# A change to a kernel

A Trainium2 kernel in raw Bass. Each change is traced through the code before it is run; then its result is given, and at the end why.

## The inputs

From the reference program:

~~~python
kernel_name = 'mk_adj_resnorm_d2_adj_128_08a8eb'
_drawn_inputs = setup_inputs
def setup_inputs(seed: int = 0):
    np.random.seed(seed)
    _w = jnp.asarray
    def _rec_inputs():
        import jax
        import jax.numpy as jnp
        _gk = jax.random.key(seed)
        x = -0.000929 + 1 * jax.random.normal(jax.random.fold_in(_gk, 1), (2708, 128), jnp.float32)
        _w = (1.0 + jnp.arange(2708, dtype=jnp.float32)) ** -0.5
        _w = _w / _w.mean()
        _pij = jnp.clip(0.00590842 * _w[:, None] * _w[None, :], 0.0, 1.0)
        _a = jax.random.uniform(jax.random.fold_in(_gk, 2), (2708, 2708)) < _pij
        _af = _a.astype(jnp.float32)
        adj = _af
        return x, adj
    x, adj = _rec_inputs()
    def _L0_gnn_setup():
        import jax, jax.numpy as jnp
        import numpy as np
        N, D = (8192, 128)
        EDGE_PROB = 0.005
        COS_EPS = 1e-08
        key = jax.random.key(seed)
        kx, ka = jax.random.split(key)
        x = jax.random.normal(kx, (N, D), dtype=jnp.float32)
        adj = (jax.random.uniform(ka, (N, N)) < EDGE_PROB).astype(jnp.float32)
        return {'t': jnp.float32(0.0), 'x': x, 'adj': adj, 'alpha': jnp.float32(0.5), 'beta': jnp.float32(1.0)}
    _L0_gnn_all = _L0_gnn_setup()
    _L0_gnn_in = {k: v for k, v in _L0_gnn_all.items() if k in ('t', 'alpha', 'beta', )}
    del _L0_gnn_all
    def _L1_gnn_setup():
        import jax, jax.numpy as jnp
        import numpy as np
        N_NODE = 4096
        N_FEA_IN = 128
        N_FEA_OUT = 128
        key = jax.random.key(seed)
        k_x, k_a, k_w, k_att = jax.random.split(key, 4)
        stdv_w = 1.0 / np.sqrt(N_FEA_OUT)
        stdv_a = 1.0 / np.sqrt(2 * N_FEA_OUT)
        X = jax.random.normal(k_x, (N_NODE, N_FEA_IN), dtype=jnp.float32)
        A = jax.random.uniform(k_a, (N_NODE, N_NODE), dtype=jnp.float32)
        W = jax.random.uniform(k_w, (N_FEA_IN, N_FEA_OUT), minval=-stdv_w, maxval=stdv_w, dtype=jnp.float32)
        a = jax.random.uniform(k_att, (1, 2 * N_FEA_OUT), minval=-stdv_a, maxval=stdv_a, dtype=jnp.float32)
        return {'X': X, 'A': A, 'W': W, 'a': a}
    _L1_gnn_all = _L1_gnn_setup()
    _L1_gnn_in = {k: v for k, v in _L1_gnn_all.items() if k in ('W', 'a', )}
    del _L1_gnn_all
    return {
        "x": x,
        "adj": adj,
        "L0_gnn_t": _L0_gnn_in["t"],
        "L0_gnn_alpha": _L0_gnn_in["alpha"],
        "L0_gnn_beta": _L0_gnn_in["beta"],
        "L1_gnn_W": _L1_gnn_in["W"],
        "L1_gnn_a": _L1_gnn_in["a"],
    }
def setup_inputs(seed=0):
    import zlib
    import numpy as np
    out = dict(_drawn_inputs(seed))
    spreads = {}
    factors = {}
    for name, (base, spread) in spreads.items():
        noise = np.random.default_rng([zlib.crc32(name.encode()), seed]).standard_normal(out[name].shape)
        drawn = base * np.exp(spread * noise) if base else spread * noise
        out[name] = jnp.asarray(drawn.astype(out[name].dtype))
    for name, factor in factors.items():
        out[name] = (out[name] * factor).astype(out[name].dtype)
    return out
~~~

## The kernel

This version passes the check below. Parts that the changes do not touch are left out, as marked.

~~~python
from contextlib import ExitStack
import concourse.bass as bass
from concourse import mybir
P = 128
N = 2708
T = 22
NP = T * P
D = 128
LAST = N - (T - 1) * P
CH = [(c * 452, min(452, N - c * 452)) for c in range(6)]
NC = len(CH)
GRP = [(g * 4, min(4, T - g * 4)) for g in range(6)]
SL = [(0, 6), (6, 6), (12, 6), (18, 4)]
UNITS = [(jt, c) for jt in range(T) for c in range(NC)]
NU = len(UNITS)
XS = 1024.0
SLOPE = 0.01
R1N = 11286
DEG = 456
EARLY = 11
# ... lines 21 to 30 stand in the diff
COS_EPS = 1e-8
ALU = mybir.AluOpType
ACT = mybir.ActivationFunctionType
AX = mybir.AxisListType
F32 = mybir.dt.float32
# ... lines 36 to 38 left out
I32 = mybir.dt.int32
class Waiting:
    def __init__(self, eng):
        self.eng = eng
        self.met = {}
    def wait_ge(self, sem, value):
        if value > self.met.get(id(sem), 0):
            self.met[id(sem)] = value
            self.eng.wait_ge(sem, value)
    def covered(self):
        return dict(self.met)
    def only(self, met):
        self.met = dict(met)
class Chain:
    def __init__(self, sem):
        self.sem = sem
        self.n = 0
    def step(self, ins):
        self.n += 1
        ins.then_inc(self.sem, 1)
        return self.n
def rows_of(t):
    return P if t < T - 1 else LAST
def adj_resnorm2_kernel(nc, x, adjT, alpha, beta, W, a, rowk, out):
    with ExitStack() as ctx:
        def sb(name, shape, dt=F32):
            return ctx.enter_context(nc.sbuf_tensor(name, shape, dt))
        def sem(name):
            return ctx.enter_context(nc.semaphore(name))
        AT = sb("AT", [P, T, N], BF16)
        R1 = sb("R1", [P, R1N])
        X = sb("X", [P, NP])
        AO = sb("AO", [P, NP])
        XN = sb("XN", [P, NP])
        Wt = sb("Wt", [P, D])
        ident = sb("ident", [P, P])
        ac = sb("ac", [P, 2])[:, :]
        sm = sb("sm", [P, 22])
        st = sb("st", [P, 13, T])
        flag = sb("flag", [1, 1], I32)
        ln = sb("ln", [P, 2, 12])
        ring = sb("ring", [P, 6, RW])
        hb = ring[:, 0:HB, 0:D]
        U = sb("U", [P, P], BF16)
        ones = sb("ones", [P, 1], BF16)
        rec = sb("rec", [P, T, 2])
        idx = sb("idx", [P, 4, T], U32)
        mk = sb("mk", [P, T])
# ... lines 87 to 94 stand in the diff
        X3 = X[:, :].rearrange("p (t d) -> p t d", t=T)
        AO3 = AO[:, :].rearrange("p (t d) -> p t d", t=T)
        xh = AO[:, 0:NP // 2].bitcast(BF16).rearrange("p (t d) -> p t d", t=T)
        xl = AO[:, NP // 2:NP].bitcast(BF16).rearrange("p (t d) -> p t d", t=T)
        Mb = R1[:, 0:NP]
        AOT = R1[:, NP:2 * NP]
        ES = R1[:, 2 * NP:3 * NP]
        Fp = [R1[:, 3 * NP + q * RW:3 * NP + (q + 1) * RW].bitcast(BF16) for q in range(6)]
        xnh = XN[:, 0:NP // 2].bitcast(FP16)
        xnl = XN[:, NP // 2:NP].bitcast(FP16)
        xp = R1[:, 3 * NP:4 * NP].bitcast(FP16).rearrange("p (t c d) -> p t c d", t=T, c=2)
        xd3 = R1[:, 0:NP].rearrange("p (t d) -> p t d", t=T)
        XWs = XN[:, :].rearrange("p (t d) -> p t d", t=T)
        srows = XN[0:2, :]
        rb = R1[:, 0:NP]
        cb = X[:, :]
        XWn = R1[:, NP:NP + T * (D + 1)].rearrange("p (t d) -> p t d", t=T)
        x1T = [R1[:, q * 512:(q + 1) * 512] for q in range(2)]
# ... lines 113 to 132 stand in the diff
        xpY = R1[:, 2 * NP:3 * NP].bitcast(FP16).rearrange("p (t c d) -> p t c d", t=T, c=2)
        bcol, sig, eal, mone = sm[:, 0:1], sm[:, 1:2], sm[:, 2:3], sm[:, 3:4]
        braw, araw = sm[:, 4:5], sm[:, 5:6]
        half, mhalf = sm[:, 7:8], sm[:, 8:9]
        tiny, ref, is0 = sm[:, 9:10], sm[:, 10:11], sm[:, 11:12]
        onec, colsum = sm[:, 15:16], is0
        pm, top = sm[:, 16:17], sm[0:1, 17:18]
# ... lines 140 to 145 stand in the diff
        xx = AO3
        s_x, s_w = sem("s_x"), sem("s_w")
        s_AT = [sem(f"s_AT{i}") for i in range(T)]
        s_ATd, s_x1d, s_sd, s_rb, s_cb = (sem(n) for n in ("s_ATd", "s_x1d", "s_sd", "s_rb", "s_cb"))
        s_rscat, s_perm, s_cscat, s_cs, s_XWs = (sem(n) for n in ("s_rscat", "s_perm", "s_cscat", "s_cs", "s_XWs"))
        s_Yd, s_x1back = sem("s_Yd"), sem("s_x1back")
        s_Yg = [sem(f"s_Yg{i}") for i in range(4)]
        s_out = [sem(f"s_out{i}") for i in range(HB)]
        s_const, s_norm, s_xlrest = sem("s_const"), sem("s_norm"), sem("s_xlrest")
        s_square, s_colsum, s_xnh, s_xh, s_ealpha = (
            sem(n) for n in ("s_square", "s_colsum", "s_xnh", "s_xh", "s_ealpha"))
        s_sq, s_xn, s_xnl, s_xlfirst, s_pm, s_flag = (
            sem(n) for n in ("s_sq", "s_xn", "s_xnl", "s_xlfirst", "s_pm", "s_flag"))
        s_colmm, s_xnT, s_scale = sem("s_colmm"), sem("s_xnT"), sem("s_scale")
        s_dve, s_dve2, s_top, s_up, s_bcol = (sem(n) for n in ("s_dve", "s_dve2", "s_top", "s_up", "s_bcol"))
        s_logit, s_z, s_exp, s_low, s_esum, s_gather, s_deg, s_degmax, s_aotA, s_aotD = (
            sem(n) for n in ("s_logit", "s_z", "s_exp", "s_low", "s_esum", "s_gather", "s_deg", "s_degmax",
                             "s_aotA", "s_aotD"))
        s_maxl, s_maxz, s_maxT, s_maxo, s_zraw = (sem(n) for n in ("s_maxl", "s_maxz", "s_maxT", "s_maxo", "s_zraw"))
        s_pad, s_xp, s_rs, s_rsum, s_aoT, s_ao = (sem(n) for n in ("s_pad", "s_xp", "s_rs", "s_rsum", "s_aoT", "s_ao"))
        s_spread, s_tail, s_rstd, s_x1 = sem("s_spread"), sem("s_tail"), sem("s_rstd"), sem("s_x1")
        s_x1T, s_x1Tc, s_xwT, s_xwTc, s_xw, s_xwc, s_sc, s_scc = (
            sem(n) for n in ("s_x1T", "s_x1Tc", "s_xwT", "s_xwTc", "s_xw", "s_xwc", "s_sc", "s_scc"))
        s_gset, s_recset, s_rkset, s_tie, s_less, s_diag, s_rowsum, s_rkmm, s_settle, s_idx3 = (
            sem(n) for n in ("s_gset", "s_recset", "s_rkset", "s_tie", "s_less", "s_diag", "s_rowsum", "s_rkmm",
                             "s_settle", "s_idx3"))
        s_scolset, s_refmm, s_refs, s_wexp, s_w3, s_blocks = (
            sem(n) for n in ("s_scolset", "s_refmm", "s_refs", "s_wexp", "s_w3", "s_blocks"))
        s_cdiag, s_cball, s_cbc, s_mask, s_win, s_winmm, s_zt, s_eexp, s_zm, s_ehi, s_E, s_tabh, s_tab = (
# ... lines 175 to 182 stand in the diff
        ATd = nc.dram_tensor("ATd", (NP, N), BF16, kind="Internal").ap()
        x1d = nc.dram_tensor("x1d", (NP, D), F32, kind="Internal").ap()
        sd = nc.dram_tensor("sd", (2, NP), F32, kind="Internal").ap()
        XWd = nc.dram_tensor("XWd", (NP, D + 1), F32, kind="Internal").ap()
        RKd = nc.dram_tensor("RKd", (NP, 2), F32, kind="Internal").ap()
        Yd = nc.dram_tensor("Yd", (NP, D), F32, kind="Internal").ap()
        Yv = Yd.rearrange("(t p) d -> p t d", p=P)
        V, S, G, TE = nc.vector, nc.scalar, nc.gpsimd, nc.tensor
        CONST, ID_OK, PC_OK = 13, 2, 4
        SMALL = [(Wt[:, :], W), (ac, a), (kc[:, :], rowk),
                 (braw, beta.broadcast_to([P, 1])), (araw, alpha.broadcast_to([P, 1]))]
# ... lines 194 to 196 left out
        for g, (t0, nb) in enumerate(GRP):
# ... lines 198 to 202 left out
        SETTLE = [5, 5, 5, 7, 5, 5, 7]
        def less_count(n):
            return n + 1 - (n >= T - 1) - (n >= 2 * T - 1)
        def settled(kind, g):
            return sum(SETTLE[:kind * 4 + g + 1])
# ... lines 208 to 215 left out
        SUMMED = len(blocks_at)
        def z_of(u):
            return tZ[u % NZ][:, 0:CH[UNITS[u][1]][1]]
        def l_of(u):
            return tL[u % NL][:, 0:CH[UNITS[u][1]][1]]
        NV = NU // 2
# ... lines 222 to 263 left out
        def _(eng):
            gp = Waiting(eng)
# ... lines 266 to 269 left out
            G.affine_select(out=ident[:, :], in_=ident[:, :], compare_op=ALU.not_equal, fill=1.0,
                            base=0, pattern=[[-1, P]], channel_multiplier=1).then_inc(s_const, 1)
# ... lines 272 to 280 left out
            G.affine_select(out=U[:, :], in_=U[:, :], compare_op=ALU.is_gt, fill=0.0,
                            base=0, pattern=[[-1, P]], channel_multiplier=1).then_inc(s_const, 1)
# ... lines 283 to 294 left out
            def attention(shifted):
# ... lines 296 to 299 left out
                for u, (jt, c) in enumerate(UNITS):
                    rows, (c0, w) = rows_of(jt), CH[c]
                    z, ES_ = ring[0:rows, u % 6, 0:w], ES[0:rows, c0:c0 + w]
                    if c == 0 and jt == T - 1:
                        gp.wait_ge(s_degmax, 1)
                        G.tensor_tensor(dis, dis, mhalf.broadcast_to([P, T]), ALU.pow)
                    gp.wait_ge(s_exp, 2 * u + 1)
# ... lines 307 to 313 left out
            gp.wait_ge(s_flag, 1)
            beta_large = eng.value_load(flag[0:1, 0:1], min_val=0, max_val=1)
            met = gp.covered()
# ... lines 317 to 322 left out
            gp.wait_ge(s_aotA, 3)
            gp.wait_ge(s_aotD, 3)
            gp.wait_ge(s_esum, NU)
            G.memset(AOT[:, N:NP], 0.0).then_inc(s_pad, 1)
            G.memset(hb[:, 0:2, :], 0.0).then_inc(s_pad, 1)
            for it in range(T):
                m, s = rows_of(it), it % 2
                gp.wait_ge(s_tail, TAIL * it + 7)
                G.tensor_tensor(ln[0:m, s, 9:10], ln[0:m, s, 8:9], mhalf[0:m, :], ALU.pow).then_inc(s_rstd, 1)
            gp.wait_ge(s_x1, T + 1)
            G.memset(onesf, 1.0).then_inc(s_gset, 1)
            G.memset(rs4, 0.0).then_inc(s_gset, 1)
            G.memset(selr, 0.0).then_inc(s_gset, 1)
            gp.wait_ge(s_gset, 3)
            G.memset(selr[0:1, :], 1.0).then_inc(s_gset, 1)
            gp.wait_ge(s_gset, 4)
# ... lines 339 to 345 stand in the diff
                for t in range(t0, t0 + nt):
                    G.indirect_dma_start(out=RKd, out_offset=bass.IndirectOffsetOnAxis(ap=idx[:, 1, t:t + 1], axis=0),
                                         in_=rec[:, t, :], in_offset=None).then_inc(s_rscat, 16)
            gp.wait_ge(s_rscat, 16 * T)
            G.dma_start(rec[:, :, :], RKd.rearrange("(t p) c -> p t c", p=P)).then_inc(s_perm, 16)
            gp.wait_ge(s_perm, 16)
            gp.wait_ge(s_spread, T)
            gp.wait_ge(s_ATd, 32)
            G.tensor_copy(idx[:, 3, :], rec[:, :, 0].bitcast(U32)).then_inc(s_idx3, 1)
            gp.wait_ge(s_idx3, 1)
# ... lines 356 to 362 left out
            gp.wait_ge(s_scolset, 1)
            for g, (t0, nt, _) in enumerate(PARTS[1]):
                gp.wait_ge(s_settle, settled(1, g))
                for t in range(t0, t0 + nt):
                    G.indirect_dma_start(out=XWd, out_offset=bass.IndirectOffsetOnAxis(ap=idx[:, 2, t:t + 1], axis=0),
                                         in_=XWn[:, t, :], in_offset=None).then_inc(s_cscat, 16)
                    if g < 2 and t % 2 and fetched < T:
                        fetch(fetched)
                        fetched += 1
                for _ in range(2 if g < 2 else 0):
                    if fetched < T:
                        fetch(fetched)
                        fetched += 1
# ... lines 376 to 387 stand in the diff
                for t in range(t0, t0 + nt):
                    G.indirect_dma_start(out=Ys[:, t, :], out_offset=None, in_=Yd,
                                         in_offset=bass.IndirectOffsetOnAxis(ap=idx[:, 3, t:t + 1], axis=0)
                                         ).then_inc(s_Yg[g], 16)
            for it in range(T):
                m, s = rows_of(it), it % 2
                gp.wait_ge(s_tail1, 5 * it + 5)
                G.tensor_tensor(ln[0:m, s, 9:10], ln[0:m, s, 8:9], mhalf[0:m, :], ALU.pow).then_inc(s_rstd1, 1)
        @block.scalar
        def _(eng):
            eng.add_instruction(mybir.InstLoadActFuncSet(act_func_set_id=LN_EXP_SET, engine=mybir.EngineType.Activation,
# ... lines 399 to 401 left out
            for t0, nt in ((0, 11), (11, 11)):
                S.activation(xx[:, t0:t0 + nt, :], X3[:, t0:t0 + nt, :], ACT.Square).then_inc(s_square, 1)
            av.wait_ge(s_colmm, 1)
            S.activation(colsum, PSALL[:, 4, 0:1], ACT.Copy).then_inc(s_colsum, 1)
            for g, (t0, nb) in enumerate(GRP):
                av.wait_ge(s_xnT, g + 1)
                S.activation(xnh[:, t0 * P:(t0 + nb) * P], PSALL[:, g % 2, 0:nb * P], ACT.Copy).then_inc(s_xnh, 1)
            S.activation(xh, X3, ACT.Copy).then_inc(s_xh, 1)
            av.wait_ge(s_w, W_IN)
            S.activation(eal, araw, ACT.Exp, scale=-1.0).then_inc(s_ealpha, 1)
            def attention(shifted):
                for u, (jt, c) in enumerate(UNITS):
# ... lines 414 to 416 left out
                    if shifted:
                        S.activation(z, z, ACT.Exp).then_inc(s_exp, 1)
                    else:
                        av.wait_ge(s_bcol, 1)
                        S.activation(z, z, ACT.Exp, scale=bcol[0:rows, :]).then_inc(s_exp, 1)
# ... lines 422 to 431 left out
                for c in range(0, NC, 2):
                    c0, w = CH[c]
# ... lines 434 to 440 left out
            met = av.covered()
# ... lines 442 to 447 left out
            def xw_part(part, g):
                t0, nb = GRP[g]
                w = nb * P
                if part == "rows":
# ... lines 452 to 454 left out
                    S.activation(x1T[g % 2][:, 0:w], PSALL[:, 4, 0:w], ACT.Copy).then_inc(s_x1Tc, 1)
                elif part == "products":
                    av.wait_ge(s_xwT, g + 1)
                    S.activation(XWT[g % 2][:, 0:w], PSALL[:, 5, 0:w], ACT.Copy).then_inc(s_xwTc, 1)
# ... lines 459 to 461 left out
                else:
                    av.wait_ge(s_sc, g + 1)
                    S.activation(srows[:, t0 * P:t0 * P + w], PSALL[0:2, 7, 0:w], ACT.Copy).then_inc(s_scc, 1)
# ... lines 465 to 468 left out
            S.dma_start(srow.unsqueeze(2), sd[1:2, :].rearrange("o (t p u) -> (o p) t u", p=P, u=1),
                        allow_slow_non_contiguous=True).then_inc(s_rb, 16)
# ... lines 471 to 473 left out
            for kind in range(2):
                for lt in range(T):
                    end = min((lt + 1) * P, N)
                    rows = end - lt * P
                    if end < N:
                        av.wait_ge(s_less, less_count(n))
                        av.wait_ge(s_rkset, 1 + 5 * kind)
                        av.wait_ge(s_rowsum, rowsums)
                        S.activation(Cb[3][0:rows, end:N], Cb[n % 3][0:rows, end:N], ACT.Copy,
                                     accum_out=racc["rc"[kind]][0:rows, 0, lt:lt + 1]).then_inc(s_rowsum, 1)
                        rowsums += 1
                    n += 1
                    if kind == 1 and lt == REFS:
                        av.wait_ge(s_refs, 7)
                        S.activation(wu, wu, ACT.Exp).then_inc(s_wexp, 1)
# ... lines 489 to 546 stand in the diff
            for g in range(1, len(GRP), 2):
                t0, nb = GRP[g]
                av.wait_ge(s_YTT, g + 1)
                av.wait_ge(s_YTd, 3)
                S.activation(Y3[:, t0:t0 + nb, :], PSALL[:, g % 2, 0:nb * P].rearrange("p (b d) -> p b d", b=nb),
                             ACT.Copy).then_inc(s_Y3a, 1)
        @block.vector
        def _(eng):
            dv = Waiting(eng)
            own = Chain(s_dve)
            def scale_of(n, source, factor, up, down):
                dv.wait_ge(s_scale, 2 * n + 1)
                k = own.step(V.tensor_reduce(top, source[0], AX.X, ALU.max))
                dv.wait_ge(own.sem, k)
# ... lines 561 to 563 left out
                dv.wait_ge(own.sem, k)
                V.reciprocal(up, down).then_inc(s_up, 1)
            for h, (t0, nt) in enumerate(((0, 11), (11, 11))):
                dv.wait_ge(s_square, h + 1)
                V.tensor_reduce(sq[:, t0:t0 + nt], xx[:, t0:t0 + nt, :], AX.X, ALU.add).then_inc(s_sq, 1)
# ... lines 569 to 573 left out
            def split_low(g):
# ... lines 575 to 577 left out
                V.tensor_tensor(xnl[:, sl], PSALL[:, g % 2, 0:nb * P], xnh[:, sl], ALU.subtract).then_inc(s_xnl, 1)
# ... lines 579 to 627 left out
            def attention(shifted):
# ... lines 629 to 669 left out
                for c in range(1, NC, 2):
                    c0, w = CH[c]
# ... lines 672 to 678 left out
            met = dv.covered()
# ... lines 680 to 685 left out
            own = Chain(s_dve2)
# ... lines 687 to 788 left out
            def settle(kind, g):
# ... lines 790 to 793 left out
                at = settled(kind, g) - SETTLE[4 * kind + g]
# ... lines 795 to 814 left out
            def references():
                dv.wait_ge(s_perm, 16)
                dv.wait_ge(s_gset, 4)
                V.tensor_copy(rsrt, rec[:, :, 1]).then_inc(s_refs, 1)
                copies = rs4[:, 0:126].rearrange("p (k c) -> p k c", k=3)
                V.tensor_copy(copies[:, :, 0:21], rec[:, 1:T, 1].unsqueeze(1).broadcast_to([P, 3, T - 1])).then_inc(s_refs, 1)
                V.tensor_copy(copies[:, :, 21:42],
                              rec[:, 0:T - 1, 1].unsqueeze(1).broadcast_to([P, 3, T - 1])).then_inc(s_refs, 1)
# ... lines 823 to 825 left out
                V.tensor_tensor(wl, rsrt, PSALL[:, 1, 0:T], ALU.subtract).then_inc(s_refs, 1)
# ... lines 827 to 829 left out
                dv.wait_ge(s_gset, 5)
                n = 0
                for q in range(3):
                    for src, start in ((wu[:, 1:T], P + 42 * q), (wl[:, 0:T - 1], 21 + 42 * q)):
# ... lines 834 to 836 left out
                        V.tensor_tensor(W3[1][:, cols], src, W3[0][:, cols], ALU.subtract).then_inc(s_w3, 1)
# ... lines 838 to 845 left out
            V.tensor_copy(XWn[:, :, D], scol).then_inc(s_scolset, 1)
            rank_start(1)
            for lt in range(T):
                rank_step(1, lt)
                if lt == REFS:
# ... lines 851 to 857 stand in the diff
            V.tensor_tensor(zt3, ident[:, :].unsqueeze(1).broadcast_to([P, T, P]),
                            cs.unsqueeze(2).broadcast_to([P, T, P]), ALU.mult).then_inc(s_cdiag, 1)
            for g, (t0, nb) in enumerate(GRP):
                dv.wait_ge(s_cball, g + 1)
                V.tensor_copy(cb[:, t0 * P:(t0 + nb) * P], PSALL[:, 6 + g % 2, 0:nb * P]).then_inc(s_cbc, 1)
            dv.wait_ge(s_cbc, 6)
            dv.wait_ge(s_refs, 7)
            V.tensor_scalar(mk[:, :], cb3[:, :, 0], ref, 0.0, ALU.add, ALU.is_gt).then_inc(s_mask, 1)
            V.tensor_scalar(low[:, 0:T - 1], cb3[:, 0:T - 1, P - 1], is0, 0.0, ALU.add, ALU.is_le).then_inc(s_mask, 1)
            V.tensor_scalar(low[:, T - 1:T], cb3[:, T - 1:T, LAST - 1], is0, 0.0, ALU.add, ALU.is_le).then_inc(s_mask, 1)
            dv.wait_ge(s_mask, 3)
            V.tensor_scalar(low, low, is_l, None, ALU.mult).then_inc(s_mask, 1)
            dv.wait_ge(s_mask, 4)
            V.scalar_tensor_tensor(mk[:, :], mk[:, :], is_u, low, ALU.mult, ALU.add).then_inc(s_mask, 1)
# ... lines 872 to 970 stand in the diff
            V.memset(orow, 1.0).then_inc(s_orow, 1)
            dv.wait_ge(s_YTa, 3)
            dv.wait_ge(s_YTd, 3)
            dv.wait_ge(s_ypad, 1)
            dv.wait_ge(s_orow, 1)
            for g in range(0, len(GRP), 2):
                t0, nb = GRP[g]
# ... lines 978 to 982 left out
            dv.wait_ge(s_dve2, k)
            V.scalar_tensor_tensor(pm, up_y, -1.0, down_y, ALU.mult, ALU.max).then_inc(s_pm, 1)
            scale_of(1, (PSALL[0:1, 2, 0:P], PSALL[:, 2, 0:1]), 1.0, up_y, down_y)
            dv.wait_ge(s_up, 2)
            for g, (t0, nt) in enumerate(SL):
                dv.wait_ge(s_Yg[g], 16 * nt)
                at = 12 + 2 * g
                split2(Ys[:, t0:t0 + nt, :], xpY[:, t0:t0 + nt], up_y, at + 1)
            def out_rows(it):
# ... lines 992 to 994 left out
                V.tensor_scalar(h, h, ln[0:m, s, 6:7], ln[0:m, s, 9:10], ALU.subtract, ALU.mult).then_inc(s_fin, 1)
            for it in range(T):
# ... lines 997 to 1002 left out
                V.tensor_reduce(h, PSALL[0:m, it % 6, 0:2 * D].rearrange("p (c d) -> p d c", c=2), AX.X,
                                ALU.add).then_inc(s_tail1, 1)
# ... lines 1005 to 1012 left out
        def _(eng):
# ... lines 1014 to 1095 left out
            met = pe.covered()
# ... lines 1097 to 1170 left out
            def rank_step(kind, lt):
# ... lines 1172 to 1178 left out
                pe.wait_ge(s_less, less_count(n))
# ... lines 1180 to 1185 left out
                m.then_inc(s_rkmm, 1)
            def references():
                pe.wait_ge(s_refs, 3)
                pe.wait_ge(s_settle, settled(0, 3))
                TE.transpose(PSALL[:, 0, 0:P], rs4, ident[:, :]).then_inc(s_refmm, 1)
                TE.matmul(PSALL[:, 1, 0:T], selr, rsrt, start=True, stop=True).then_inc(s_refmm, 1)
            def block_sums(t):
                pe.wait_ge(s_w3, 12)
                pe.wait_ge(s_wexp, 2)
                pe.wait_ge(s_refs, 6)
                pe.wait_ge(s_settle, settled(1, 0))
                pe.wait_ge(s_AT[t], 32)
                for c, (c0, w) in enumerate(CH):
                    if c == 5:
                        pe.wait_ge(s_settle, settled(1, 0))
                    for q in range(2):
                        m = TE.matmul(PSALL[:, c, 0:w], W3[q][:, t * P:(t + 1) * P], AT[:, t, c0:c0 + w],
                                      start=(t == 0 and q == 0), stop=(t == T - 1 and q == 1))
                    m.then_inc(s_blocks, 1)
            for lt in range(T):
                rank_step(0, lt)
            for lt in range(T):
                rank_step(1, lt)
                if lt == REFS:
# ... lines 1210 to 1221 stand in the diff
                          start=True, stop=True).then_inc(s_cball, 1)
            for t in range(MID, MID + 3):
                block_sums(t)
            pe.wait_ge(s_mask, 5)
            pe.wait_ge(s_cbc, 6)
            TE.matmul(PSALL[0:1, 6, 0:T], n_below, mk[:, :], start=True, stop=True).then_inc(s_winmm, 1)
            TE.matmul(PSALL[0:1, 7, 0:T], n_above, mk[:, :], start=True, stop=True).then_inc(s_winmm, 1)
            for t in range(MID + 3, T):
# ... lines 1230 to 1252 stand in the diff
                                          start=False, stop=False)
                for b, c0, w in pair:
                    TE.matmul(PSALL[:, b, 0:1], U[0:1, :], ones[0:1, :], start=False, stop=True).then_inc(s_num, 1)
            for v in range(NV + LAG):
                if v < NV:
                    num(v)
# ... lines 1259 to 1265 stand in the diff
            pe.wait_ge(s_YTa, 3)
            pe.wait_ge(s_YTd, 3)
            pe.wait_ge(s_ypad, 1)
            for g, (t0, nb) in enumerate(GRP):
                if g >= 2 and g % 2 == 0:
# ... lines 1271 to 1273 left out
                for q in range(nb):
                    m = TE.transpose(PSALL[:, g % 2, q * P:(q + 1) * P], YT[:, (t0 + q) * P:(t0 + q + 1) * P],
# ... lines 1276 to 1293 left out
def kernel(x, adj, L0_gnn_t, L0_gnn_alpha, L0_gnn_beta, L1_gnn_W, L1_gnn_a):
# ... lines 1295 to 1301 left out
    at = np.zeros((NP, N), adj.dtype)
# ... lines 1303 to 1319 left out
~~~

## The check

Each version is built for the chip and then run in the instruction-level simulator with its race detector on. The run must end, and the outputs must be finite and agree with the reference within bounds. A version can fail by a data race, a semaphore race, a deadlock, NaN or inf, wrong values, a read of memory that it has not written, or a refusal by the build. The simulator fills memory that was never written with NaN and refuses most reads of bytes that still belong to an earlier tile. The race detector takes semaphore waits and drains, with what follows from them, as order. Queue order serves between TensorE's matmuls and transposes, except in the row-tile case below; on another engine it does not order a compute instruction's write after an earlier compute instruction's read, whatever the distance. It also counts as data races, when nothing orders them, two engines on one PSUM bank and 32-partition quadrant, reads included; two matmuls from different row tiles of one tiling mode into one bank and quadrant; and two Pool instructions in which different Q7 cores both read or both write the same 16 partitions, the cores being counted from each operand's start partition. A wait on an engine's compute instruction covers its earlier compute instructions. Most reads of SBUF or PSUM bytes last written under another tensor's name are refused, padding included.

## Change 1, to the kernel above

~~~diff
--- before.py
+++ after.py
@@ -21,10 +21,11 @@
 HB = 5
 RW = 452
 LN_EXP_SET = 6
-WN = 4
+WN = 3
+DENB = 3 * ((T + WN - 1) // WN)
+EMPTY = -2.0 ** 30
 MID, REFS = 13, 5
 TINY = 2.0 ** -64
-LNZ = -40.0
 WMAX = 80.0
 BETA_PLAIN = 16.0
 LN_EPS = 1e-5
@@ -87,8 +88,8 @@
         mk2 = ring[:, 5, 256:256 + T]
         kc = sb("kc", [P, 6])
         is_u, is_l, tab_part, e_part, n_above, n_below = (kc[:, q:q + 1] for q in range(6))
-        win = sb("win", [1, 4 * T], I32)
-        winf = ring[0:1, 5, 0:4 * T]
+        win = sb("win", [1, 5 * T], I32)
+        winf = ring[0:1, 5, 0:6 * T]
         racc = {w: ring[:, 4, o:o + 2 * T].rearrange("p (q t) -> p q t", q=2) for w, o in (("r", 0), ("c", 64))}
         tie = ring[:, 3, 0:P].bitcast(BF16).rearrange("p (q j) -> p q j", q=2)
         PSALL = ctx.enter_context(nc.psum_tensor("PSALL", [P, 8, 512], F32))
@@ -113,20 +114,27 @@
         XWT = [R1[:, 1024 + q * 512:1024 + (q + 1) * 512] for q in range(2)]
         Cb = [R1[:, 5654 + q * 1408:5654 + (q + 1) * 1408].bitcast(BF16) for q in range(4)]
         W3 = [XN[:, q * 1408:(q + 1) * 1408].bitcast(BF16) for q in range(2)]
-        zt = R1[:, 2 * NP:3 * NP]
-        zt3 = zt.rearrange("p (t j) -> p t j", t=T)
+        DEN0 = N
+        NDEN = T + 2 * WN
+        den_f = R1[:, DEN0:DEN0 + T * P]
+        den_f3 = den_f.rearrange("p (t j) -> p t j", t=T)
+        den_b = R1[:, DEN0:DEN0 + NDEN * P].bitcast(BF16).rearrange("p (t c j) -> p t c j", t=NDEN, c=2)
+        zt = den_f
+        zt3 = den_f3
+        RB1 = DEN0 + NDEN * P
+        rb01 = R1[:, RB1:RB1 + N]
+        emptied = R1[:, RB1:RB1 + T * D // 2].bitcast(BF16)
+        tab = R1[:, RB1 + N:RB1 + N + N // 2].bitcast(BF16)
+        fw = R1[:, RB1 + N + N // 2:RB1 + N + N // 2 + WN * P]
+        fw3 = fw.rearrange("p (t j) -> p t j", t=WN)
+        rest = RB1 + N + N // 2 + WN * P
+        EX = AO[:, 1408:2816].bitcast(BF16)
+        Ehi = ring[:, :, :].rearrange("p s w -> p (s w)")[:, 0:1408].bitcast(BF16)
         cb3 = cb.rearrange("p (t j) -> p t j", t=T)
-        den_f = [R1[:, NP:2 * NP], R1[:, 2 * NP:3 * NP]]
-        den_b = [v.bitcast(BF16).rearrange("p (t c j) -> p t c j", t=T, c=2) for v in den_f]
-        fw = R1[:, 3 * NP:3 * NP + WN * P]
-        fw3 = fw.rearrange("p (t j) -> p t j", t=WN)
-        tab = R1[:, 3 * NP + WN * P:3 * NP + WN * P + N // 2].bitcast(BF16)
-        Ehi, EX = (AO[:, q * 1408:(q + 1) * 1408].bitcast(BF16) for q in range(2))
-        rest = 3 * NP + WN * P + N // 2
-        spare = [AO[:, q * RW:(q + 1) * RW] for q in range(3)]
-        slots = [ring[:, q, :] for q in range(6)] + [R1[:, rest + q * RW:rest + (q + 1) * RW] for q in range(2)] + spare
-        NZ, NL = 7, 4
-        tL, tZ = slots[3:3 + NL], slots[0:3] + slots[3 + NL:]
+        slots = [ring[:, 5, :], R1[:, rest:rest + RW]] + [AO[:, q * RW:(q + 1) * RW] for q in range(3)]
+        slots += [ring[:, q, :] for q in range(5)]
+        NZ, NL = 7, 3
+        tL, tZ = slots[0:NL], slots[NL:]
         YT = R1[:, 0:NP]
         Y3 = R1[:, NP:2 * NP].rearrange("p (t d) -> p t d", t=T)
         Ys = XWs
@@ -140,6 +148,8 @@
         up_x, down_x, up_y, down_y = (sm[:, q:q + 1] for q in range(18, 22))
         sq, nrm, rn, deg, dis, rs, rrs, scol, srow, cs, rsrt, wu, wl = (st[:, i, :] for i in range(13))
         onesf, rs4, selr = (ring[:, q, 0:P] for q in range(3))
+        onesb = ring[:, 3, 2 * P:2 * P + P // 2].bitcast(BF16)
+        c99, c01, isempty = rs, rrs, dis
         orow = ring[0:1, 5, 0:P]
         base = sq
         low = mk2[:, 0:T]
@@ -175,8 +185,9 @@
             sem(n) for n in ("s_cdiag", "s_cball", "s_cbc", "s_mask", "s_win", "s_winmm", "s_zt", "s_eexp", "s_zm",
                              "s_ehi", "s_E", "s_tabh", "s_tab"))
         s_denz, s_dene, s_denb = sem("s_denz"), sem("s_dene"), sem("s_denb")
-        s_num, s_ln, s_zi, s_leaky, s_sub, s_att1, s_guard, s_y = (
-            sem(n) for n in ("s_num", "s_ln", "s_zi", "s_leaky", "s_sub", "s_att1", "s_guard", "s_y"))
+        s_num, s_ln, s_z1, s_sub, s_att1, s_y = (sem(n) for n in ("s_num", "s_ln", "s_z1", "s_sub", "s_att1", "s_y"))
+        s_empty, s_emptymm, s_rbm, s_rb01, s_c99, s_winset = (
+            sem(n) for n in ("s_empty", "s_emptymm", "s_rbm", "s_rb01", "s_c99", "s_winset"))
         s_ypad, s_YTa, s_YTd, s_orow, s_YTT, s_Y3d, s_Y3a, s_yp = (
             sem(n) for n in ("s_ypad", "s_YTa", "s_YTd", "s_orow", "s_YTT", "s_Y3d", "s_Y3a", "s_yp"))
         s_H, s_tail1, s_rstd1, s_fin = sem("s_H"), sem("s_tail1"), sem("s_rstd1"), sem("s_fin")
@@ -339,7 +350,8 @@
             gp.wait_ge(s_sd, 16)
             gp.wait_ge(s_scc, 6)
             G.memset(XN[:, :], 0.0).then_inc(s_gset, 1)
-            gp.wait_ge(s_gset, 5)
+            G.memset(onesb, 1.0).then_inc(s_gset, 1)
+            gp.wait_ge(s_gset, 6)
             gp.wait_ge(s_recset, 2)
             for g, (t0, nt, _) in enumerate(PARTS[0]):
                 gp.wait_ge(s_settle, settled(0, g))
@@ -376,12 +388,8 @@
             gp.wait_ge(s_cs, 16)
             for t in range(fetched, T):
                 fetch(t)
-            for u in range(NU):
-                gp.wait_ge(s_ln, u + 1)
-                gp.wait_ge(s_leaky, u + 1)
-                G.tensor_tensor(z_of(u), z_of(u), l_of(u), ALU.subtract).then_inc(s_sub, 1)
             gp.wait_ge(s_y, NU)
-            gp.wait_ge(s_guard, NU)
+            gp.wait_ge(s_sub, NU)
             G.memset(YT[:, N:NP], 0.0).then_inc(s_ypad, 1)
             gp.wait_ge(s_Yd, 32)
             for g, (t0, nt) in enumerate(SL):
@@ -489,58 +497,46 @@
                         S.activation(wl, wl, ACT.Exp, scale=SLOPE).then_inc(s_wexp, 1)
             av.wait_ge(s_zt, 2)
             S.activation(zt, zt, ACT.Exp).then_inc(s_eexp, 1)
-            def den_exp(jt):
-                s = jt % 2
-                av.wait_ge(s_win, 6)
-                wide = eng.value_load(win[0:1, 3 * T + jt:3 * T + jt + 1], min_val=0, max_val=1)
-                av.wait_ge(s_denz, 2 * (jt + 1))
+            reg = {}
+            def den_exp(jt, wide):
+                if not wide:
+                    av.wait_ge(s_win, 8)
+                    reg["wide"] = eng.value_load(win[0:1, 3 * T + jt:3 * T + jt + 1], min_val=0, max_val=1)
                 met = av.covered()
-                with eng.If(wide == 0):
-                    S.activation(fw, fw, ACT.Exp).then_inc(s_dene, 1)
+                with eng.If(reg["wide"] == wide):
+                    av.wait_ge(s_denz, 2 * (jt + 1))
+                    part = den_f if wide else fw
+                    S.activation(part, part, ACT.Exp).then_inc(s_dene, 1)
                 av.only(met)
-                with eng.Else():
-                    S.activation(den_f[s], den_f[s], ACT.Exp).then_inc(s_dene, 1)
-                av.only(met)
-            def scores(u):
-                jt, c = UNITS[u]
-                c0, w = CH[c]
-                av.wait_ge(s_rb, 32)
-                av.wait_ge(s_cs, 16)
-                if u < NZ:
-                    av.wait_ge(s_blocks, 6 * T)
-                    av.wait_ge(s_E, 1)
-                else:
-                    av.wait_ge(s_y, u - NZ + 1)
-                S.activation(z_of(u), rb[:, c0:c0 + w], ACT.Identity, bias=cs[:, jt:jt + 1]).then_inc(s_zi, 1)
-            den_exp(0)
+            den_exp(0, 0)
             av.wait_ge(s_zm, 1)
-            av.wait_ge(s_x1d, 16)
             S.activation(Ehi, zt, ACT.Copy).then_inc(s_ehi, 1)
+            den_exp(0, 1)
             for c, (c0, w) in enumerate(CH):
                 av.wait_ge(s_blocks, 6 * (T - 1) + c + 1)
+                av.wait_ge(s_rb01, 1)
                 S.activation(tab[:, c0:c0 + w], PSALL[:, c, 0:w], ACT.Copy).then_inc(s_tabh, 1)
-            for u in range(2):
-                scores(u)
             for v in range(NV):
                 jt, cp = v // 3, v % 3
                 for u in (2 * v, 2 * v + 1):
                     av.wait_ge(s_num, u + 1)
                     if u < NL:
                         av.wait_ge(s_E, 1)
+                        av.wait_ge(s_winset, 2)
                     else:
-                        av.wait_ge(s_guard, u - NL + 1)
+                        av.wait_ge(s_sub, u - NL + 1)
                     av.wait_ge(s_const, CONST)
                     S.activation(l_of(u), PSALL[:, 6 + u % 2, 0:CH[UNITS[u][1]][1]], ACT.Ln, bias=tiny).then_inc(s_ln, 1)
-                if cp == 1 and jt + 1 < T:
-                    den_exp(jt + 1)
-                if v + 1 < NV:
-                    for u in (2 * v + 2, 2 * v + 3):
-                        scores(u)
+                if cp == 0 and jt + 1 < T:
+                    den_exp(jt + 1, 0)
                 for u in (2 * v, 2 * v + 1):
                     av.wait_ge(s_sub, u + 1)
-                    S.activation(z_of(u), z_of(u), ACT.Exp).then_inc(s_att1, 1)
+                    av.wait_ge(s_c99, 2)
+                    S.activation(z_of(u), z_of(u), ACT.Exp, bias=c01[:, jt:jt + 1]).then_inc(s_att1, 1)
+                if cp == 2 and jt + 1 < T:
+                    den_exp(jt + 1, 1)
             av.wait_ge(s_y, NU)
-            av.wait_ge(s_guard, NU)
+            av.wait_ge(s_sub, NU)
             for c in range(1, NC, 2):
                 c0, w = CH[c]
                 S.activation(YT[:, c0:c0 + w], PSALL[:, c, 0:w], ACT.Copy).then_inc(s_YTa, 1)
@@ -851,7 +847,23 @@
                     references()
                 for g in settles_after(1, lt):
                     settle(1, g)
+            empty_ok = own.step(V.tensor_scalar(isempty, deg, 0.0, EMPTY, ALU.is_equal, ALU.mult))
+            dv.wait_ge(s_rkmm, less_count(2 * T - 1))
+            dv.wait_ge(s_rowsum, less_count(2 * T - 1))
+            dv.wait_ge(s_diag, 2 * T)
+            dv.wait_ge(s_dve2, empty_ok)
+            V.tensor_tensor(emptied.rearrange("p (t j) -> p t j", t=T), ident[:, :].unsqueeze(1).broadcast_to([P, T, P]),
+                            isempty.unsqueeze(2).broadcast_to([P, T, P]), ALU.mult).then_inc(s_empty, 1)
+            for c, (c0, w) in enumerate(CH):
+                dv.wait_ge(s_emptymm, c + 1)
+                V.tensor_tensor(rb[:, c0:c0 + w], rb[:, c0:c0 + w], PSALL[:, 6 + c % 2, 0:w], ALU.add).then_inc(s_rbm, 1)
+            dv.wait_ge(s_rbm, 6)
+            V.tensor_scalar(rb01, rb[:, 0:N], SLOPE, None, ALU.mult).then_inc(s_rb01, 1)
+            for q in range(2):
+                V.memset(winf[0:1, 5 * T + q:6 * T:2], float(T + q * WN)).then_inc(s_winset, 1)
             dv.wait_ge(s_cs, 16)
+            V.tensor_scalar(c99, cs, 1.0 - SLOPE, None, ALU.mult).then_inc(s_c99, 1)
+            V.tensor_scalar(c01, cs, SLOPE, None, ALU.mult).then_inc(s_c99, 1)
             dv.wait_ge(s_rkmm, less_count(2 * T - 1))
             dv.wait_ge(s_rowsum, less_count(2 * T - 1))
             dv.wait_ge(s_diag, 2 * T)
@@ -872,99 +884,113 @@
             V.tensor_scalar(zt, cb, ref, None, ALU.add).then_inc(s_zt, 1)
             dv.wait_ge(s_zt, 1)
             V.scalar_tensor_tensor(zt, zt, SLOPE, zt, ALU.mult, ALU.max).then_inc(s_zt, 1)
-            lof, hif, bf, ff = (winf[0:1, q * T:(q + 1) * T] for q in range(4))
+            lof, hif, bf, ff, of, sf = (winf[0:1, q * T:(q + 1) * T] for q in range(6))
             dv.wait_ge(s_winmm, 2)
+            dv.wait_ge(s_winset, 2)
             V.tensor_copy(lof, PSALL[0:1, 6, 0:T]).then_inc(s_win, 1)
             V.tensor_scalar(hif, PSALL[0:1, 7, 0:T], -1.0, float(T), ALU.mult, ALU.add).then_inc(s_win, 1)
             dv.wait_ge(s_win, 2)
             V.tensor_scalar(bf, lof, float(T - WN), None, ALU.min).then_inc(s_win, 1)
             V.tensor_tensor(ff, hif, lof, ALU.subtract).then_inc(s_win, 1)
             dv.wait_ge(s_win, 4)
+            V.tensor_tensor(of, sf, bf, ALU.subtract).then_inc(s_win, 1)
             V.tensor_scalar(ff, ff, WN + 0.5, None, ALU.is_gt).then_inc(s_win, 1)
-            dv.wait_ge(s_win, 5)
-            V.tensor_copy(win[0:1, :], winf[0:1, :]).then_inc(s_win, 1)
+            dv.wait_ge(s_win, 6)
+            V.scalar_tensor_tensor(of, ff, 0.5, of, ALU.is_lt, ALU.mult).then_inc(s_win, 1)
+            dv.wait_ge(s_win, 7)
+            V.tensor_copy(win[0:1, :], winf[0:1, 0:5 * T]).then_inc(s_win, 1)
             where = {}
             def den_scores(jt):
-                s = jt % 2
-                d3 = den_f[s].rearrange("p (t j) -> p t j", t=T)
-                cbj = cb3[:, jt, :].unsqueeze(1)
-                dv.wait_ge(s_win, 6)
+                dv.wait_ge(s_win, 8)
                 where["base"] = eng.value_load(win[0:1, 2 * T + jt:2 * T + jt + 1], min_val=0, max_val=T - WN)
                 where["wide"] = eng.value_load(win[0:1, 3 * T + jt:3 * T + jt + 1], min_val=0, max_val=1)
-                dv.wait_ge(s_cscat, 16 * T)
-                if jt >= 1:
-                    dv.wait_ge(s_denb, 18 * jt)
-                    dv.wait_ge(s_E, 1)
-                if jt >= 2:
-                    dv.wait_ge(s_num, 6 * (jt - 1))
                 met = dv.covered()
                 with eng.If(where["wide"] == 0):
-                    V.tensor_tensor(fw3, cbj.broadcast_to([P, WN, P]),
+                    if jt:
+                        dv.wait_ge(s_denb, DENB * jt)
+                    V.tensor_tensor(fw3, cb3[:, jt, :].unsqueeze(1).broadcast_to([P, WN, P]),
                                     rsrt[:, bass.ds(where["base"], WN)].unsqueeze(2).broadcast_to([P, WN, P]),
                                     ALU.add).then_inc(s_denz, 1)
                     dv.wait_ge(s_denz, 2 * jt + 1)
                     V.scalar_tensor_tensor(fw, fw, SLOPE, fw, ALU.mult, ALU.max).then_inc(s_denz, 1)
                 dv.only(met)
-                with eng.Else():
-                    V.tensor_tensor(d3, cbj.broadcast_to([P, T, P]), rsrt.unsqueeze(2).broadcast_to([P, T, P]),
-                                    ALU.add).then_inc(s_denz, 1)
-                    dv.wait_ge(s_denz, 2 * jt + 1)
-                    V.scalar_tensor_tensor(den_f[s], den_f[s], SLOPE, den_f[s], ALU.mult, ALU.max).then_inc(s_denz, 1)
-                dv.only(met)
             def den_halves(jt):
-                s = jt % 2
-                d3 = den_f[s].rearrange("p (t j) -> p t j", t=T)
-                hi_, lo_ = den_b[s][:, :, 0, :], den_b[s][:, :, 1, :]
-                at = 18 * jt
-                dv.wait_ge(s_dene, jt + 1)
+                s = T + jt % 2 * WN
                 met = dv.covered()
                 with eng.If(where["wide"] == 0):
-                    V.tensor_copy(hi_[:, bass.ds(where["base"], WN), :], fw3).then_inc(s_denb, 1)
-                    dv.wait_ge(s_denb, at + 1)
-                    V.tensor_tensor(lo_[:, bass.ds(where["base"], WN), :], fw3, hi_[:, bass.ds(where["base"], WN), :],
-                                    ALU.subtract).then_inc(s_denb, 17)
+                    dv.wait_ge(s_dene, jt + 1)
+                    if jt >= 2:
+                        dv.wait_ge(s_num, 6 * (jt - 1))
+                    V.tensor_copy(den_b[:, s:s + WN, 0, :], fw3).then_inc(s_denb, 1)
+                    dv.wait_ge(s_denb, DENB * jt + 1)
+                    V.tensor_tensor(den_b[:, s:s + WN, 1, :], fw3, den_b[:, s:s + WN, 0, :],
+                                    ALU.subtract).then_inc(s_denb, DENB - 1)
                 dv.only(met)
-                with eng.Else():
-                    for g, (t0, nb) in enumerate(GRP):
-                        f, k = fw3[:, 0:nb, :], at + 3 * g
-                        if g:
-                            dv.wait_ge(s_denb, k)
-                        V.tensor_copy(f, d3[:, t0:t0 + nb, :]).then_inc(s_denb, 1)
-                        dv.wait_ge(s_denb, k + 1)
-                        V.tensor_copy(hi_[:, t0:t0 + nb, :], f).then_inc(s_denb, 1)
-                        dv.wait_ge(s_denb, k + 2)
-                        V.tensor_tensor(lo_[:, t0:t0 + nb, :], f, hi_[:, t0:t0 + nb, :], ALU.subtract).then_inc(s_denb, 1)
+            def den_all(jt):
+                met = dv.covered()
+                with eng.If(where["wide"] == 1):
+                    if jt:
+                        dv.wait_ge(s_denb, DENB * jt)
+                        dv.wait_ge(s_num, 6 * jt)
+                    dv.wait_ge(s_E, 1)
+                    V.tensor_tensor(den_f3, cb3[:, jt, :].unsqueeze(1).broadcast_to([P, T, P]),
+                                    rsrt.unsqueeze(2).broadcast_to([P, T, P]), ALU.add).then_inc(s_denz, 1)
+                    dv.wait_ge(s_denz, 2 * jt + 1)
+                    V.scalar_tensor_tensor(den_f, den_f, SLOPE, den_f, ALU.mult, ALU.max).then_inc(s_denz, 1)
+                    dv.wait_ge(s_dene, jt + 1)
+                    for g, t in enumerate(range(0, T, WN)):
+                        nb, at = min(WN, T - t), DENB * jt + 3 * g
+                        if at:
+                            dv.wait_ge(s_denb, at)
+                        V.tensor_copy(fw3[:, 0:nb, :], den_f3[:, t:t + nb, :]).then_inc(s_denb, 1)
+                        dv.wait_ge(s_denb, at + 1)
+                        V.tensor_copy(den_b[:, t:t + nb, 0, :], fw3[:, 0:nb, :]).then_inc(s_denb, 1)
+                        dv.wait_ge(s_denb, at + 2)
+                        V.tensor_tensor(den_b[:, t:t + nb, 1, :], fw3[:, 0:nb, :], den_b[:, t:t + nb, 0, :],
+                                        ALU.subtract).then_inc(s_denb, 1)
                 dv.only(met)
             den_scores(0)
             den_halves(0)
             dv.wait_ge(s_eexp, 1)
-            dv.wait_ge(s_x1d, 16)
             V.tensor_tensor(zt3, zt3, mk[:, :].unsqueeze(2).broadcast_to([P, T, P]), ALU.mult).then_inc(s_zm, 1)
             dv.wait_ge(s_ehi, 1)
+            dv.wait_ge(s_x1d, 16)
             V.scalar_tensor_tensor(EX, Ehi, e_part, zt, ALU.mult, ALU.add).then_inc(s_E, 1)
+            den_all(0)
             for c, (c0, w) in enumerate(CH):
                 dv.wait_ge(s_tabh, c + 1)
                 V.scalar_tensor_tensor(tab[:, c0:c0 + w], tab[:, c0:c0 + w], tab_part, PSALL[:, c, 0:w],
                                        ALU.mult, ALU.add).then_inc(s_tab, 1)
-            def leaky(u):
-                dv.wait_ge(s_zi, u + 1)
-                V.scalar_tensor_tensor(z_of(u), z_of(u), SLOPE, z_of(u), ALU.mult, ALU.max).then_inc(s_leaky, 1)
+            def attention_scores(u):
+                jt, c = UNITS[u]
+                c0, w = CH[c]
+                dv.wait_ge(s_c99, 2)
+                dv.wait_ge(s_rb01, 1)
+                if u < NZ:
+                    dv.wait_ge(s_E, 1)
+                    dv.wait_ge(s_blocks, 6 * T)
+                else:
+                    dv.wait_ge(s_y, u - NZ + 1)
+                V.scalar_tensor_tensor(z_of(u), rb[:, c0:c0 + w], c99[:, jt:jt + 1], rb01[:, c0:c0 + w],
+                                       ALU.add, ALU.max).then_inc(s_z1, 1)
             for u in range(2):
-                leaky(u)
+                attention_scores(u)
             for v in range(NV):
                 jt, cp = v // 3, v % 3
                 if cp == 0 and jt + 1 < T:
                     den_scores(jt + 1)
-                if v + 1 < NV:
-                    for u in (2 * v + 2, 2 * v + 3):
-                        leaky(u)
                 for u in (2 * v, 2 * v + 1):
-                    dv.wait_ge(s_att1, u + 1)
-                    V.scalar_tensor_tensor(z_of(u), l_of(u), LNZ, z_of(u), ALU.is_gt, ALU.mult).then_inc(s_guard, 1)
+                    if u + 2 < NU:
+                        attention_scores(u + 2)
+                    dv.wait_ge(s_ln, u + 1)
+                    dv.wait_ge(s_z1, u + 1)
+                    V.tensor_tensor(z_of(u), z_of(u), l_of(u), ALU.subtract).then_inc(s_sub, 1)
                 if cp == 1 and jt + 1 < T:
                     den_halves(jt + 1)
+                if cp == 2 and jt + 1 < T:
+                    den_all(jt + 1)
             dv.wait_ge(s_y, NU)
-            dv.wait_ge(s_guard, NU)
+            dv.wait_ge(s_att1, NU)
             for c in range(0, NC, 2):
                 c0, w = CH[c]
                 V.tensor_copy(YT[:, c0:c0 + w], PSALL[:, c, 0:w]).then_inc(s_YTd, 1)
@@ -1210,12 +1236,22 @@
                     references()
                 if lt in blocks_at:
                     block_sums(blocks_at[lt])
-            for t in range(SUMMED, MID):
+            for t in range(SUMMED, SUMMED + 2):
+                block_sums(t)
+            pe.wait_ge(s_empty, 1)
+            pe.wait_ge(s_gset, 6)
+            pe.wait_ge(s_settle, settled(1, 2))
+            for c, (c0, w) in enumerate(CH):
+                if c >= 2:
+                    pe.wait_ge(s_rbm, c - 1)
+                TE.matmul(PSALL[:, 6 + c % 2, 0:w], onesb, emptied[:, c0:c0 + w], start=True, stop=True).then_inc(s_emptymm, 1)
+            for t in range(SUMMED + 2, MID):
                 block_sums(t)
             pe.wait_ge(s_cdiag, 1)
             pe.wait_ge(s_gset, 4)
             pe.wait_ge(s_settle, settled(1, 2))
             for g, (t0, nb) in enumerate(GRP):
+                pe.wait_ge(s_rbm, 6)
                 if g >= 2:
                     pe.wait_ge(s_cbc, g - 1)
                 TE.matmul(PSALL[:, 6 + g % 2, 0:nb * P], onesf, zt[:, t0 * P:(t0 + nb) * P],
@@ -1230,23 +1266,25 @@
                 block_sums(t)
             reg = {}
             def num(v):
-                jt, s = v // 3, (v // 3) % 2
+                jt = v // 3
                 pair = [(6 + q, *CH[UNITS[2 * v + q][1]]) for q in range(2)]
-                pe.wait_ge(s_win, 6)
+                pe.wait_ge(s_win, 8)
                 if v % 3 == 0:
                     reg["lo"] = eng.value_load(win[0:1, jt:jt + 1], min_val=0, max_val=T)
                     reg["hi"] = eng.value_load(win[0:1, T + jt:T + jt + 1], min_val=0, max_val=T)
-                pe.wait_ge(s_denb, 18 * (jt + 1))
-                if v:
-                    pe.wait_ge(s_ln, 2 * v)
+                    reg["off"] = eng.value_load(win[0:1, 4 * T + jt:4 * T + jt + 1], min_val=0, max_val=T + WN)
+                pe.wait_ge(s_denb, DENB * (jt + 1))
                 pe.wait_ge(s_E, 1)
-                pe.wait_ge(s_tab, UNITS[2 * v + 1][1] + 1)
-                for b, c0, w in pair:
+                for q, (b, c0, w) in enumerate(pair):
+                    pe.wait_ge(s_tab, UNITS[2 * v + q][1] + 1)
+                    if v:
+                        pe.wait_ge(s_ln, 2 * v - 1 + q)
                     TE.matmul(PSALL[:, b, 0:w], EX[:, jt * P:(jt + 1) * P], tab[:, c0:c0 + w], start=True, stop=False)
                 with eng.If(reg["lo"] < reg["hi"]):
                     with eng.Fori(reg["lo"], reg["hi"]) as k:
+                        at = nc.s_assert_within(k + reg["off"], 0, NDEN - 1, skip_runtime_bounds_check_because="a window tile, or one of all")
                         for part in range(2):
-                            d = den_b[s][:, bass.ds(k, 1), part, :].rearrange("p o j -> p (o j)")
+                            d = den_b[:, bass.ds(at, 1), part, :].rearrange("p o j -> p (o j)")
                             for b, c0, w in pair:
                                 TE.matmul(PSALL[:, b, 0:w], d,
                                           AT[:, bass.ds(k, 1), c0:c0 + w].rearrange("p o j -> p (o j)"),
@@ -1259,7 +1297,7 @@
                 if v >= LAG:
                     for u in (2 * (v - LAG), 2 * (v - LAG) + 1):
                         jt, c = UNITS[u]
-                        pe.wait_ge(s_guard, u + 1)
+                        pe.wait_ge(s_att1, u + 1)
                         pe.wait_ge(s_XWs, 16)
                         TE.matmul(PSALL[:, c, 0:CH[c][1]], XWs[:, jt, :], z_of(u),
                                   start=(jt == 0), stop=(jt == T - 1)).then_inc(s_y, 1)
~~~

### Trace

1. The diff, in order.
 - WN 4→3, DENB=24, EMPTY=-2^30; LNZ goes.
 - `win` has 5T ints, `winf` 6T floats in ring 5.
 - R1 is re-cut: den_f/zt, den_b, rb01/emptied, tab, fw, one slot. Ehi moves to the ring, EX stays in AO; NL 4→3.
 - onesb takes ring 3; c99, c01, isempty alias rs, rrs, dis.
 - Semaphores: s_zi, s_leaky, s_guard out; s_z1, s_empty, s_emptymm, s_rbm, s_rb01, s_c99, s_winset in.
 - Pool: onesb memset added, subtraction loop removed.
 - ACT: den_exp split by width, scores removed, Exp gets bias c01.
 - DVE: empty rows added to rb, offsets, den_all, attention_scores, subtraction.
 - PE: six matmuls on banks 6 and 7, `k + reg["off"]`, y waits on s_att1.

2. R1 in words: den_f 2708..5524; window tiles 5524..6292 (28·128 from 2708); rb01 6292..9000; emptied 6292..7700; tab 9000..10354; fw 10354..10738; slot 10738..11190, inside 11286.

3. SBUF, bytes per partition: AT 119152, R1 45144, X/AO/XN 33792, Wt and ident 1024, ring 10848, U 256, st 1144, rec 176, idx 352, mk, sm and ln 272, ac, flag, ones and kc 38, win 440. The sum is 212638. Rounding each to 32 gives about 212800, against the roughly 208 KiB = 212992 the Trainium skill gives in its SBUF page. It fits narrowly.

4. Does zt, now at 2708..5524, overwrite XWn (2816..5654) while the column scatters read it? The old `dv.wait_ge(s_cscat, 16 * T)` is gone. Before the first zt write DVE has `dv.wait_ge(s_cs, 16)`. cs is the sorted score column read back from what the scatters store. The line issuing it is left out, but its data needs all 22 scatters and the version above passes with this load, so it is likely issued behind a wait for them, and s_cs then follows them.

5. Does zt hit rb's tail 2708..2816? Scores use rb[:, 0:N] only. Ranks are finished: DVE waits s_rkmm, s_rowsum (21+21=42=less_count(43)) and s_diag before emptied. These waits also free Cb 5654..11286 for emptied, rb01 and fw. ACT's tab write waits s_rb01, which lies behind them.

6. Empty rows. isempty is -2^30 where deg is 0; emptied is its diagonal in bf16, where -2^30 is exact. onesb sums over partitions, giving the value at each column. PE: c=0,1 take banks 6,7; c=2 waits s_rbm 1; c=5 waits s_rbm 4. cball waits s_rbm 6. DVE writes rb01 over emptied after s_rbm 6, hence after s_emptymm 6. onesb's writer is the sixth s_gset increment, and PE waits 6. Waits for 5 still mean XN's memset, since Pool's earlier instruction is covered. deg's padding lanes are written in left-out lines.

7. Does `range(SUMMED, SUMMED + 2)` repeat a block? The definition of `blocks_at` is left out; nothing printed puts SUMMED above 11.

8. Algebra. DVE gives max(rb+0.99cs, 0.01rb), subtracts l, and ACT adds 0.01cs: exactly leaky(rb+cs)-l. For an empty row this is about -1.07e7+44, and Exp gives 0, which replaces the guard. l stays finite through `bias=tiny`.

9. Offsets. sf is 22 or 25 by parity; bf=min(lo,19). A narrow window has hi-lo≤3, so k-bf≤2 and the index is 22..24 or 25..27, matching `s = T + jt % 2 * WN`. Wide has off 0. `of` peaks at 25, the load's maximum. s_win counts: lof 1, hif 2, bf 3, ff 4, of 5, ff 6, of 7, copy 8; all consumers wait 8.

10. denb per jt: narrow 1+23=24; wide 8 groups·3=24. fw is reused only after DENB·jt. Window parity waits s_num 6(jt-1): for jt=2, six, meaning jt=0 is consumed. The wide region waits s_num 6jt. den_all(0) waits s_E, after both zt readers.

11. Can the wide path hang? At jt=0 DVE skips the narrow bodies, does zm, waits s_ehi and makes E, then writes den_f. ACT after Ehi enters den_exp(0,1) and waits s_denz 2: no cycle. Middle trip, v=32 (jt=10, cp=2): DVE's scores for u+2=67 wait s_y 61, unit 60, pair 30. PE reaches that pair at iteration 30+LAG. LAG is left out. With 1 or 2 that iteration is at most 32, whose num needs only jt=10. With 3 it would be num(33), needing jt=11's denominators, which a wide den_all makes only after these scores. The printed lines do not settle LAG; with LAG of 3 a cycle would need a wide tile.

12. The rest of that trip: ln(64) waits s_sub 62 and ln(65) waits s_sub 63, both from v=31. DVE then subtracts 64 and 65, ACT exponentiates, and den_exp(11,1) meets den_all(11). In the last trips u+2<NU stops the scores and jt+1<T stops new tiles.

13. Slots. Ehi fills ring 0..2 and 52 words of ring 3. Its write follows s_zm, after s_cbc 6 ended onesf's use and s_rbm 6 ended onesb's. z slots are AO[452..1356] and rings 0..4, first written after s_E, which is after s_ehi and s_x1d. l slots are ring 5, R1 rest and AO[0..452]; ACT waits s_E, so the winf copy and mask reads are over. A z slot is rewritten after s_y; an l slot after s_sub.

14. PSUM banks 6 and 7: `pe.wait_ge(s_ln, 2 * v - 1 + q)` covers ACT's read of each bank separately, at v=1 giving 1 and 2. y writes banks 0..5 only after iteration LAG; tab reads of banks 0 and 1 precede it through s_tab 1 and 2 in num(0), and later banks likewise.

15. Tail: DVE waits s_y and s_att1 NU; ACT and Pool wait s_y and s_sub NU. The pad memset at 2708..2816 meets finished den reads. orow in ring 5 is written after s_att1 NU, which implies s_sub NU.

16. No fault follows from the printed lines. The riskiest new access is zt over XWn, closed by `dv.wait_ge(s_cs, 16)`; the residual risks are the unseen LAG, the narrow SBUF margin and the reuse of dis. The forecast is a pass.

Verdict before the run: it passes the check (chance of passing: 73 in 100).

### Result

The version passed the check. It also gave the right result on a Trainium2 chip.

## Why change 1 passed

A near version deadlocked:

~~~text
DeadlockException: Deadlock detected!
simulate(): machine quiescent with 7 timeline(s) still parked — deadlock:
  Core 0: DVE waits for ACT, ACT waits for DVE.
  The program has branches, so an instruction said to be still to come may never run.
  Core 0: DVE is stuck at I-7536 (TensorCopy, kernel.py:922): s_dene (Sem230) is 0 and must be >= 1. ACT I-2701 (Activation, kernel.py:509) would add 1, but comes 5 instructions after I-2687, where ACT is stuck; 43 more instructions would add to it.
[cut]
~~~

From that version to this one:

~~~diff
--- before.py
+++ after.py
@@ -501,5 +501,5 @@
             def den_exp(jt, wide):
                 if not wide:
-                    av.wait_ge(s_win, 7)
+                    av.wait_ge(s_win, 8)
                     reg["wide"] = eng.value_load(win[0:1, 3 * T + jt:3 * T + jt + 1], min_val=0, max_val=1)
                 met = av.covered()
@@ -509,7 +509,7 @@
                     S.activation(part, part, ACT.Exp).then_inc(s_dene, 1)
                 av.only(met)
+            den_exp(0, 0)
             av.wait_ge(s_zm, 1)
             S.activation(Ehi, zt, ACT.Copy).then_inc(s_ehi, 1)
-            den_exp(0, 0)
             den_exp(0, 1)
             for c, (c0, w) in enumerate(CH):
@@ -897,8 +897,10 @@
             V.tensor_scalar(ff, ff, WN + 0.5, None, ALU.is_gt).then_inc(s_win, 1)
             dv.wait_ge(s_win, 6)
+            V.scalar_tensor_tensor(of, ff, 0.5, of, ALU.is_lt, ALU.mult).then_inc(s_win, 1)
+            dv.wait_ge(s_win, 7)
             V.tensor_copy(win[0:1, :], winf[0:1, 0:5 * T]).then_inc(s_win, 1)
             where = {}
             def den_scores(jt):
-                dv.wait_ge(s_win, 7)
+                dv.wait_ge(s_win, 8)
                 where["base"] = eng.value_load(win[0:1, 2 * T + jt:2 * T + jt + 1], min_val=0, max_val=T - WN)
                 where["wide"] = eng.value_load(win[0:1, 3 * T + jt:3 * T + jt + 1], min_val=0, max_val=1)
@@ -1267,5 +1269,5 @@
                 jt = v // 3
                 pair = [(6 + q, *CH[UNITS[2 * v + q][1]]) for q in range(2)]
-                pe.wait_ge(s_win, 7)
+                pe.wait_ge(s_win, 8)
                 if v % 3 == 0:
                     reg["lo"] = eng.value_load(win[0:1, jt:jt + 1], min_val=0, max_val=T)
~~~

The easiest place to break is the first narrow window. On DVE, `den_halves(0)` comes before the `s_zm` product, and its narrow body waits `dv.wait_ge(s_dene, jt + 1)`, which is 1. On ACT the only source of that first increment in the narrow case is `den_exp(0, 0)`. This version issues it before `av.wait_ge(s_zm, 1)`, and it needs only `s_win` and `s_denz` 2, both given by DVE before `den_halves(0)`. So ACT raises `s_dene`, DVE makes the halves and then `s_zm`, ACT writes Ehi, and DVE goes on to `s_E`.

The near version had `den_exp(0, 0)` after the Ehi copy. Its message has DVE at a TensorCopy with `s_dene` 0 where 1 is needed, and names Activation I-2701 as a later ACT instruction that would add it. ACT was stuck at I-2687, likely the wait for `s_zm`, which DVE gives only after `den_halves(0)`. The deciding rule is queue order: DVE and ACT each run their instructions in order, and the code put the increment that each needed behind the other's own wait.

The wide case has no such cycle: `den_all(0)` stands after `s_E`, and `den_exp(0, 1)` after the Ehi copy.

The trace in hindsight. The forecast was right, but the deciding order was not tested. Step 11 followed tile 0 only as wide, where "DVE skips the narrow bodies"; the narrow case, in which `den_halves(0)` needs `den_exp(0, 0)` before `s_zm`, was left out, and the near version hung there. Step 12 is false in "both from v=31": `s_sub` 62 is unit 61, from v=30, and only 63 is unit 62, from v=31; no cycle follows. Step 16 names zt over XWn as riskiest, with a sound closing wait. Steps 4, 6, 7 and 11 rested on left-out lines: the cs load, the padding of deg, `blocks_at` and LAG. The result settles that these, and the SBUF margin, do no harm for the inputs run; a wide tile late in the loop is shown only if those inputs produced one.

To carry over. When a change splits a step into two runtime branches placed at different points of two engines' queues, walk the first trip once for each branch value and check that every increment a wait needs stands before the other engine's own wait on that result.
